# A change to a kernel

A Trainium2 kernel in raw Bass. Each change is traced through the code before it is run; then its result is given, and at the end why.

## The inputs

From the reference program:

~~~python
kernel_name = 'mk_macaron_d1_jaxref_r8_8bfac5'
~~~

The reference program's inputs, by name, type and shape:

~~~text
L0_attn_x: float32 [2, 1024, 128]
L0_attn_W_attn: float32 [128, 384]
L0_attn_b_attn: float32 [384]
L0_attn_W_proj: float32 [128, 128]
L0_attn_b_proj: float32 [128]
L0_attn_score_gain: float32 []
L0_ffn_gate_w: float32 [128, 8]
L0_ffn_gate_bias: float32 [8]
L0_ffn_w_gate: float32 [8, 128, 64]
L0_ffn_w_up: float32 [8, 128, 64]
L0_ffn_w_down: float32 [8, 64, 128]
L0_ffn_sw_gate: float32 [128, 128]
L0_ffn_sw_up: float32 [128, 128]
L0_ffn_sw_down: float32 [128, 128]
~~~

## The kernel

This version passes the check below. Parts that the changes do not touch are left out, as marked.

~~~python
from contextlib import ExitStack
import concourse.bass as bass
from concourse import mybir
F32 = mybir.dt.float32
BF16 = mybir.dt.bfloat16
ALU = mybir.AluOpType
ACT = mybir.ActivationFunctionType
P = 128
B, T, C = 2, 1024, 128
N_HEAD = 16
D = C // N_HEAD
N = B * T
NT = N // P
SPAN = 512
NSPAN = N // SPAN
TPS = SPAN // P
E, I = 8, 64
NCH = E * I // P
HCH = NCH + 1
EPS = 1e-5
PARTS = 3
KROWS = PARTS * PARTS * D
G = 4
NQUAD = B * N_HEAD // G
QPB = NQUAD // B
NB = T // P
ROUNDS = [(0, None), (1, 7), (2, 6), (3, 5), (4, None)]
NR = len(ROUNDS)
STEPS = NR * G
PAIR = 2
HB = B * N_HEAD
QUARTERS = P // HB
QT = T // QUARTERS
HEAD_ROW = [N_HEAD, 0]
def width(block):
    return T - block * P
def tile_blocks(r):
    main, extra = ROUNDS[r]
    out = [(main, main * P, main * P)]
    if extra is not None:
        out.append((extra, 0, extra * P))
    return out
def tile_low(r):
    main, extra = ROUNDS[r]
    return 0 if extra is not None else main * P
def bank_pieces(lo, hi):
    return [(a, b) for a, b in ((lo, min(hi, SPAN)), (max(lo, SPAN), hi)) if a < b]
def upper_by_vector(r, g):
    return g % 2 == 1
def square_by_gpsimd(r, g):
    return g < 3
class Chain:
    def __init__(self, engine, sem):
        self.engine, self.sem, self.n = engine, sem, 0
    def __call__(self, instruction):
        self.n += 1
        instruction.then_inc(self.sem, 1)
        self.engine.wait_ge(self.sem, self.n)
def build(nc, x_in, w_attn, b_attn, w_proj, b_proj, score_gain, gate_w, gate_bias,
          w_gate, w_up, w_down, sw_gate, sw_up, sw_down, out):
    ctx = ExitStack()
    with ctx:
        def sb(name, shape, dt=F32):
            return ctx.enter_context(nc.sbuf_tensor(name, shape, dt))
        def sem(name):
            return ctx.enter_context(nc.semaphore(name))
        m = type("Memory", (), {})()
        m.X = sb("X", [P, NT, C])
        m.xnT = sb("xnT", [P, N])
        m.WG = sb("WG", [P, HCH * P])
        m.WU = sb("WU", [P, HCH * P])
        m.WD = sb("WD", [P, HCH, C])
        m.WA = sb("WA", [P, 3 * C])
        m.WP = sb("WP", [P, C])
        m.gw = sb("gw", [P, 32])
        m.gb = sb("gb", [P, E])
        m.bqk = sb("bqk", [P, 2])
        m.bv = sb("bv", [P, C])
        m.bp = sb("bp", [P, C])
        m.gain = sb("gain", [P, 1])
        m.ginv = sb("ginv", [P, 1])
        m.ident = sb("ident", [P, P])
        m.identb = sb("identb", [P, P], BF16)
        m.sel = sb("sel", [P, NCH * P], BF16)
        m.ones_rows = sb("ones_rows", [P, 32])
        m.V = sb("V", [P, NQUAD, NB, G * D])
        m.upper = sb("upper", [P, NB, (B + 2) * N_HEAD])
        m.den = [sb(f"den{i}", [P, QT]) for i in range(B)]
        m.low = [sb(f"low{i}", [P, QT]) for i in range(B)]
        m.stats = sb("stats", [P, NT, 6])
        m.mv = sb("mv", [P, NT, 2])
        m.eps = sb("eps", [P, 1])
        m.table = sb("table", [P, 1])
        m.spread = sb("spread", [P, QUARTERS, B, N_HEAD * D])
        m.Q = [sb(f"Q{i}", [P, G, T], BF16) for i in range(2)]
        m.K = [sb(f"K{i}", [P, G, T], BF16) for i in range(2)]
        m.masks = sb("masks", [P, NR - 1, T], BF16)
        m.Vq = sb("Vq", [P, NB, G, 32])
        m.arena = sb("arena", [P, 29 * 1024])
        m.psum = [ctx.enter_context(nc.psum_tensor(f"bank{i}", [P, 2 * SPAN], F32)) for i in range(4)]
        q_dram = nc.dram_tensor("q_parts", [B * N_HEAD, PARTS * D, T], BF16, kind="Internal").ap()
        k_dram = nc.dram_tensor("k_parts", [B * N_HEAD, PARTS * D, T], BF16, kind="Internal").ap()
        att_dram = nc.dram_tensor("att", [B * N_HEAD, 4, D, T], F32, kind="Internal").ap()
        m.gate_loaded = sem("gate_loaded")
        m.weights_loaded = sem("weights_loaded")
        m.parts_stored = sem("parts_stored")
        m.qk_loaded = [sem("qk_loaded0"), sem("qk_loaded1")]
        load_and_constants(nc, m, sem, x_in, w_attn, b_attn, w_proj, b_proj, score_gain, gate_w,
                           gate_bias, w_gate, w_up, w_down, sw_gate, sw_up, sw_down)
        ffn(nc, m, sem, "f1", attention_constants)
        store_rest = project_qkv(nc, m, sem, q_dram, k_dram)
        attention(nc, m, sem, q_dram, k_dram, att_dram, store_rest)
        ffn(nc, m, sem, "f2", None, out)
class Arena:
    def __init__(self, m, at=0):
        self.flat, self.at = m.arena, at
    def take(self, n, dt=F32):
        words = n if dt == F32 else n // 2
        view = self.flat[:, self.at:self.at + words]
        self.at += words
        assert self.at <= self.flat.shape[1], self.at
        return view if dt == F32 else view.bitcast(dt)
WEIGHT_DMAS = 13
def load_and_constants(nc, m, sem, x_in, w_attn, b_attn, w_proj, b_proj, score_gain, gate_w,
                       gate_bias, w_gate, w_up, w_down, sw_gate, sw_up, sw_down):
    x_loaded, made = [sem(f"x_loaded{i}") for i in range(NSPAN)], sem("constants_made")
    gw_zeroed, stats_ready = sem("gw_zeroed"), sem("x_stats")
    x_v = x_in.rearrange("b (n p) c -> p (b n) c", p=P)
    row = lambda v: v.rearrange("(a n) -> a n", a=1)
    with nc.Block() as block:
        @block.sync
        def _(sp):
            for i in range(NSPAN):
                t = slice(i * TPS, (i + 1) * TPS)
                sp.dma_start(m.X[:, t, :], x_v[:, t, :]).then_inc(x_loaded[i], 16)
            sp.wait_ge(x_loaded[NSPAN - 2], 16)
            sp.dma_start(m.WU[:, 0:E * I].rearrange("h (e i) -> h e i", e=E),
                         w_up.rearrange("e h i -> h e i")).then_inc(m.weights_loaded, 16)
            sp.dma_start(m.WD[:, 0:NCH, :], w_down.rearrange("(c e) i h -> (e i) c h", e=E // NCH))\
                .then_inc(m.weights_loaded, 16)
            sp.dma_start(m.WD[:, NCH, :], sw_down).then_inc(m.weights_loaded, 16)
            sp.dma_start(m.WU[:, E * I:], sw_up).then_inc(m.weights_loaded, 16)
        @block.scalar
        def _(act):
            act.wait_ge(gw_zeroed, 1)
            act.dma_start(m.gw[:, 0:E], gate_w).then_inc(m.gate_loaded, 16)
            act.dma_start(m.gb[:, :], row(gate_bias).to_broadcast([P, E])).then_inc(m.gate_loaded, 16)
            act.wait_ge(made, 1)
            nc.scalar.activation(m.table[:, :], m.eps[:, :], ACT.Sqrt)
            act.wait_ge(x_loaded[NSPAN - 2], 16)
            act.dma_start(m.WG[:, 0:E * I].rearrange("h (e i) -> h e i", e=E),
                          w_gate.rearrange("e h i -> h e i")).then_inc(m.weights_loaded, 16)
            act.dma_start(m.WG[:, E * I:], sw_gate).then_inc(m.weights_loaded, 16)
            act.dma_start(m.WA[:, :], w_attn).then_inc(m.weights_loaded, 16)
            act.dma_start(m.WP[:, :], w_proj).then_inc(m.weights_loaded, 16)
            for n in range(2):
                act.dma_start(m.bqk[:, n:n + 1], b_attn[n * C:(n + 1) * C].rearrange("(p a) -> p a", a=1))\
                    .then_inc(m.weights_loaded, 16)
            act.dma_start(m.bv[:, :], row(b_attn[2 * C:3 * C]).to_broadcast([P, C])).then_inc(m.weights_loaded, 16)
            act.dma_start(m.bp[:, :], row(b_proj).to_broadcast([P, C])).then_inc(m.weights_loaded, 16)
            act.dma_start(m.gain[:, :], score_gain.to_broadcast([P, 1])).then_inc(m.weights_loaded, 16)
        @block.gpsimd
        def _(pool):
            nc.gpsimd.memset(m.gw[:, :], 0.0).then_inc(gw_zeroed, 1)
            nc.gpsimd.memset(m.eps[:, :], EPS).then_inc(made, 1)
            nc.gpsimd.memset(m.ident[:, :], 0.0).then_inc(made, 1)
            nc.gpsimd.memset(m.identb[:, :], 0.0).then_inc(made, 1)
            nc.gpsimd.memset(m.sel[:, :], 0.0).then_inc(made, 1)
            link = Chain(pool, made)
            link.n = 4
            for t in (m.ident, m.identb):
                pool.wait_ge(made, 4)
                link(nc.gpsimd.affine_select(out=t[:, :], in_=t[:, :], compare_op=ALU.not_equal, fill=1.0,
                                             base=0, pattern=[[-1, P]], channel_multiplier=1))
            for part in range(PARTS):
                link(nc.gpsimd.affine_select(out=m.sel[:, :], in_=m.sel[:, :], compare_op=ALU.not_equal,
                                             fill=1.0, base=-E * part, pattern=[[-1, E], [0, I]],
                                             channel_multiplier=1))
        @block.vector
        def _(dve):
            for i in range(NSPAN):
                dve.wait_ge(x_loaded[i], 16)
                span_stats(nc, m, i, stats_ready)
                span_moments(nc, m, dve, i, stats_ready)
def attention_constants(nc, m, sem, pool):
    zeroed, made = sem("operands_zeroed"), sem("attention_constants")
    for t in (*m.Q, *m.K):
        nc.gpsimd.memset(t[64:P, :, :].rearrange("p g t -> p (g t)").bitcast(F32), 0.0).then_inc(zeroed, 1)
    pool.wait_ge(zeroed, 4)
    nc.gpsimd.memset(m.ones_rows[:, :], 0.0).then_inc(made, 1)
    nc.gpsimd.memset(m.spread[:, :, :, :], 0.0).then_inc(made, 1)
    nc.gpsimd.memset(m.Vq[:, :, :, :], 0.0).then_inc(made, 1)
    nc.gpsimd.memset(m.masks[:, :, :], 1.0).then_inc(made, 1)
    nc.gpsimd.memset(m.upper[:, :, :], 0.0)
    for b in range(B):
        nc.gpsimd.memset(m.den[b][:, :], 1.0)
        nc.gpsimd.memset(m.low[b][:, :], 0.0)
    link = Chain(pool, made)
    link.n = 4
    pool.wait_ge(made, 4)
    link(nc.gpsimd.memset(m.ones_rows[:, 2 * D:3 * D], 1.0))
    link(nc.gpsimd.memset(m.Vq[:, :, :, D:2 * D], 1.0))
    for n in range(QUARTERS):
        last = nc.gpsimd.affine_select(out=m.spread[:, n], in_=m.spread[:, n], compare_op=ALU.not_equal,
                                       fill=1.0, base=-HB * n - HEAD_ROW[0],
                                       pattern=[[HEAD_ROW[0] - HEAD_ROW[1], B], [-1, N_HEAD], [0, D]],
                                       channel_multiplier=1)
    for r in range(NR - 1):
        for blk, col, seq in tile_blocks(r):
            d = m.masks[:, r, col:col + P]
            last = nc.gpsimd.affine_select(out=d, in_=d, compare_op=ALU.is_ge, fill=0.0, base=0,
                                           pattern=[[1, P]], channel_multiplier=-1)
    link(last)
def span_stats(nc, m, i, stats_ready):
    for k in range(TPS):
        t = bass.ds(i * TPS + k, 1)
        last = nc.vector.bn_stats(m.stats[:, t, :].rearrange("p a k -> p (a k)"),
                                  m.X[:, t, :].rearrange("p a c -> p (a c)"))
    last.then_inc(stats_ready, 1)
def span_moments(nc, m, dve, i, stats_ready):
    dve.wait_ge(stats_ready, i + 1)
    for t in range(i * TPS, (i + 1) * TPS):
        nc.vector.bn_aggr(m.mv[:, t, :], m.stats[:, t, :])
def layer_norm(nc, m, sem, tag, a, banks):
    s = type("Norm", (), {})()
    s.xn = a.take(NT * C).rearrange("p (n c) -> p n c", n=NT)
    s.std = a.take(NT)
    s.rstd = a.take(NT)
    s.banks = banks
    s.std_ready, s.rstd_ready = sem(tag + "_std_ready"), sem(tag + "_rstd_ready")
    s.xn_ready, s.xt_ready, s.xnT_ready = sem(tag + "_xn_ready"), sem(tag + "_xt_ready"), sem(tag + "_xnT_ready")
    return s
def norm_vector(nc, m, s, dve):
    dve.wait_ge(s.std_ready, 1)
    nc.vector.reciprocal(s.rstd, s.std).then_inc(s.rstd_ready, 1)
    dve.wait_ge(s.rstd_ready, 1)
    for t in range(NT):
        nc.vector.tensor_scalar(s.xn[:, t, :], m.X[:, t, :], m.mv[:, t, 0:1], s.rstd[:, t:t + 1],
                                ALU.subtract, ALU.mult).then_inc(s.xn_ready, 1)
def norm_root(nc, m, s, act):
    nc.scalar.activation(s.std, m.mv[:, :, 1], ACT.Sqrt, bias=m.eps[:, 0:1]).then_inc(s.std_ready, 1)
def norm_take(nc, m, s, act, i):
    act.wait_ge(s.xt_ready, i + 1)
    nc.scalar.activation(m.xnT[:, i * SPAN:(i + 1) * SPAN], s.banks[i % 2], ACT.Copy).then_inc(s.xnT_ready, 1)
def norm_transpose(nc, m, s, pe, i):
    if i >= 2:
        pe.wait_ge(s.xnT_ready, i - 1)
    for k in range(TPS):
        t = i * TPS + k
        pe.wait_ge(s.xn_ready, t + 1)
        last = nc.tensor.transpose(s.banks[i % 2][:, k * P:(k + 1) * P], s.xn[:, t, :], m.ident[:, :])
    last.then_inc(s.xt_ready, 1)
def ffn(nc, m, sem, tag, beside=None, out=None):
# ... lines 254 to 262 left out
    wsum, winv = a.take(NT), a.take(NT)
    parts = a.take(NT * PARTS * E, BF16).rearrange("p (n k e) -> p n k e", n=NT, k=PARTS)
    wT = a.take(N, BF16)
    silu = a.take(2 * SPAN).rearrange("p (k n) -> p k n", k=2)
    hid = a.take(3 * SPAN).rearrange("p (k n) -> p k n", k=3)
    HID = [0, 1, 2, 0, 1]
    USED = [0, -1, 1, 2, 3]
# ... lines 270 to 286 left out
    with nc.Block() as block:
        @block.tensor
        def _(pe):
            def down(i, c, first):
                if c == NCH:
                    pe.wait_ge(prod_ready, i * HCH + HCH)
                else:
                    pe.wait_ge(hid_ready, i * NCH + c + 1)
                if c == 0 and not first:
                    pe.wait_ge(y_ready, i)
                mm = nc.tensor.matmul(down_ps, m.WD[:, c, :], hid[:, HID[c], :], start=(c == 0), stop=(c == NCH))
                if c == NCH:
                    mm.then_inc(down_done, 1)
            def turn_back(n):
                pe.wait_ge(y_ready, n)
                for k in range(TPS):
                    last = nc.tensor.transpose(back_ps[:, k * P:(k + 1) * P], yT[:, k * P:(k + 1) * P], m.ident[:, :])
                last.then_inc(yt_ready, 1)
            def products(i, c, again):
                x = m.xnT[:, bass.ds(i * SPAN, SPAN)]
                if again:
                    pe.wait_ge(silu_ready, i * HCH + USED[c])
                nc.tensor.matmul(gate_ps[c % 2], m.WG[:, c * P:(c + 1) * P], x, start=True, stop=True)\
                    .then_inc(gate_ready, 1)
                if again:
                    pe.wait_ge(prod_ready, i * HCH + USED[c])
                nc.tensor.matmul(up_ps[c % 2], m.WU[:, c * P:(c + 1) * P], x, start=True, stop=True)\
                    .then_inc(up_ready, 1)
            def spread(i, c, again):
                if again:
                    pe.wait_ge(hid_ready, i * NCH + (c - 1))
                nc.tensor.matmul(spread_ps[c % 2], m.sel[:, c * P:(c + 1) * P],
                                 wT[:, bass.ds(i * SPAN, SPAN)], start=True, stop=True)\
                    .then_inc(spread_ready, 1)
            def turn_weights(j):
                for k in range(TPS):
                    last = nc.tensor.transpose(wt_ps[32 * j:32 * j + PARTS * E, k * P:(k + 1) * P],
                                               parts[:, j * TPS + k, :, :].rearrange("p k e -> p (k e)"), m.identb[:, :])
                last.then_inc(wt_ready, 1)
            def span(i, first):
                for c in range(HCH):
# ... lines 328 to 330 left out
                    if c < NCH:
                        spread(i, c, again)
                    if first and c == 3:
                        pe.wait_ge(parts_ready, 2)
                        for j in range(1, NSPAN):
# ... lines 336 to 338 left out
                    elif not first:
                        down(i - 1, NCH, False)
                    if c == 1 and not first:
                        turn_back(i)
            for i in range(NSPAN):
                norm_transpose(nc, m, s, pe, i)
            for i in range(NSPAN):
                pe.wait_ge(s.xnT_ready, i + 1)
                if tag == "f1" and i == 0:
                    pe.wait_ge(m.gate_loaded, 16 * 2)
                last = nc.tensor.matmul(logit_ps[32 * i:32 * (i + 1), :], m.gw[:, :],
# ... lines 350 to 369 left out
        def _(act):
# ... lines 371 to 376 left out
            def take_out(n):
                act.wait_ge(down_done, n)
                nc.scalar.activation(yT, down_ps, ACT.Copy, scale=0.5).then_inc(y_ready, 1)
            def take_weights(j):
                act.wait_ge(wt_ready, j + 1)
                nc.scalar.activation(wT[0:PARTS * E, j * SPAN:(j + 1) * SPAN], wt_ps[32 * j:32 * j + PARTS * E, 0:SPAN],
                                     ACT.Copy).then_inc(wT_ready, 1)
            def span(i, first):
                for c in range(HCH):
                    if first and c == 2:
                        act.wait_ge(wT_zeroed, 1)
                        take_weights(0)
                    if first and c == 4:
                        for j in range(1, NSPAN):
                            take_weights(j)
# ... lines 392 to 394 left out
                    nc.scalar.activation(silu[:, c % 2, :], gate_ps[c % 2], ACT.Silu).then_inc(silu_ready, 1)
                    if c == 0 and not first:
                        take_out(i)
            span(0, True)
# ... lines 399 to 405 left out
            def _(sp):
                out_v = out.rearrange("b (n p) c -> p (b n) c", p=P)
                for i in range(NSPAN):
                    t = slice(i * TPS, (i + 1) * TPS)
                    sp.wait_ge(x_added, i + 1)
                    sp.dma_start(out_v[:, t, :], m.X[:, t, :]).then_inc(stored, 16)
                sp.wait_ge(stored, 16 * NSPAN)
        @block.gpsimd
        def _(pool):
            nc.gpsimd.memset(wT.bitcast(F32), 0.0).then_inc(wT_zeroed, 1)
            if beside is not None:
                pool.wait_ge(wT_zeroed, 1)
                beside(nc, m, sem, pool)
        @block.vector
        def _(dve):
# ... lines 421 to 430 left out
            def count_better(v, won, rank, n):
                for d in range(1, n):
                    nc.vector.tensor_tensor(won[:, :, d:n, d - 1], v[:, :, 0:n - d], v[:, :, d:n], ALU.is_ge)
                    last = nc.vector.tensor_tensor(won[:, :, 0:d, d - 1], v[:, :, n - d:n], v[:, :, 0:d], ALU.is_gt)
                link(last)
                link(nc.vector.tensor_reduce(rank, won, mybir.AxisListType.X, ALU.add))
            def pick_groups(t):
                link(nc.vector.tensor_tensor(gsum[:, t], score[:, t, 0:E:2], score[:, t, 1:E:2], ALU.add))
                count_better(gsum[:, t], gwon[:, t], grank[:, t], E // 2)
                for k in range(2):
                    last = nc.vector.scalar_tensor_tensor(kept[:, t, k:E:2], grank[:, t], 2.0, score[:, t, k:E:2],
                                                          ALU.is_lt, ALU.mult)
                link(last)
            def pick_experts(t):
                count_better(kept[:, t], won[:, t], rank[:, t], E)
                link(nc.vector.scalar_tensor_tensor(weight[:, t], rank[:, t], 2.0, score[:, t], ALU.is_lt, ALU.mult))
            def weigh(t):
                link(nc.vector.tensor_reduce(wsum[:, t], weight[:, t], mybir.AxisListType.X, ALU.add))
                link(nc.vector.tensor_scalar(wsum[:, t], wsum[:, t], 1e-20, None, ALU.add))
                link(nc.vector.reciprocal(winv[:, t], wsum[:, t]))
                inv = winv[:, t].unsqueeze(2).to_broadcast([P, t.stop - t.start, E])
                link(nc.vector.scalar_tensor_tensor(weight[:, t], weight[:, t], 2.5, inv, ALU.mult, ALU.mult))
                link(nc.vector.tensor_copy(parts[:, t, 0, :], weight[:, t]))
                link(nc.vector.tensor_tensor(rest[:, t], weight[:, t], parts[:, t, 0, :], ALU.subtract))
                link(nc.vector.tensor_copy(parts[:, t, 1, :], rest[:, t]))
                nc.vector.tensor_tensor(parts[:, t, 2, :], rest[:, t], parts[:, t, 1, :], ALU.subtract)\
                    .then_inc(parts_ready, 1)
# ... lines 458 to 461 left out
            def add_to_x(n):
                dve.wait_ge(yt_ready, n)
                xs = m.X[:, bass.ds((n - 1) * TPS, TPS), :].rearrange("p n c -> p (n c)")
                nc.vector.tensor_tensor(xs, back_ps, xs, ALU.add).then_inc(x_added, 1)
                if out is None:
                    dve.wait_ge(x_added, n)
                    span_stats(nc, m, n - 1, stats_ready)
            def span(i, first):
                for c in range(HCH):
# ... lines 471 to 474 left out
                    if c < NCH:
                        dve.wait_ge(prod_ready, i * HCH + c + 1)
                        dve.wait_ge(spread_ready, i * NCH + c + 1)
                        nc.vector.tensor_tensor(h, h, spread_ps[c % 2], ALU.mult).then_inc(hid_ready, 1)
                    if first and c == 0:
                        pick_groups(later)
                    if first and c == 1:
                        pick_experts(later)
                    if first and c == 2:
                        weigh(later)
                    if c == 2 and not first:
                        add_to_x(i)
            span(0, True)
# ... lines 488 to 495 left out
def load_quad(nc, m, sp, q_dram, k_dram, q, buf):
    rows = lambda v, lo, hi: v[bass.ds(q * G, G), lo * D:hi * D, :].rearrange("h r t -> r h t")
    for turn in range(PARTS):
        at = turn * PARTS
        sp.dma_start(m.Q[buf][at * D:(at + PARTS) * D, :, :], rows(q_dram, 0, PARTS)).then_inc(m.qk_loaded[buf], 16)
        for lo, hi in ((turn, PARTS), (0, turn)):
            if lo < hi:
                sp.dma_start(m.K[buf][at * D:(at + hi - lo) * D, :, :], rows(k_dram, lo, hi))\
                    .then_inc(m.qk_loaded[buf], 16)
                at += hi - lo
LOAD_DMAS = 3 * PARTS - 1
def project_qkv(nc, m, sem, q_dram, k_dram):
# ... lines 508 to 511 left out
    late = Arena(m, (2 + 1) * G * T + G * SPAN + 2 * G * T)
    parts = {w: [late.take(N, BF16) for _ in range(PARTS)] for w in "qk"}
    sign, neg, qbias = a.take(1), a.take(1), a.take(1)
    ksum, kmean = a.take(NSPAN), a.take(B)
# ... lines 516 to 522 left out
    of = lambda v, b: v[:, b * T:(b + 1) * T]
    def store_parts(sp, b, h0, h1, done):
        for n, ready in enumerate((high, middle, low)):
            for w, dram in (("q", q_dram), ("k", k_dram)):
                sp.wait_ge(ready[w], b + 1)
                rows = dram[b * N_HEAD + h0:b * N_HEAD + h1, n * D:(n + 1) * D, :]
                sp.dma_start(rows, of(parts[w][n], b)[h0 * D:h1 * D, :]).then_inc(done, 16)
    with nc.Block() as block:
        @block.tensor
        def _(pe):
            def project(w, b, rows, read):
                n = "qk".index(w)
                for i in range(spb * b, spb * (b + 1)):
                    if b:
                        pe.wait_ge(*read)
                    nc.tensor.matmul(banks[2 * n + i % spb], m.WA[:, n * C:(n + 1) * C],
                                     m.xnT[:, i * SPAN:(i + 1) * SPAN], start=True, stop=True).then_inc(rows, 1)
            def values(b):
                for i in range(spb * b, spb * (b + 1)):
                    if b:
                        pe.wait_ge(v_out, i - spb + 1)
                    for k in range(TPS):
                        t = i * TPS + k
                        last = nc.tensor.matmul(banks[4 + i % spb][:, k * P:(k + 1) * P],
                                                m.xnT[:, t * P:(t + 1) * P], m.WA[:, 2 * C:], start=True, stop=True)
                    last.then_inc(v_rows, 1)
# ... lines 549 to 560 left out
            def q_full(b):
                for i in range(spb * b, spb * (b + 1)):
                    act.wait_ge(q_rows, i + 1)
                    nc.scalar.activation(full["q"][:, i * SPAN:(i + 1) * SPAN], banks[i % spb], ACT.Identity,
                                         bias=qbias[:, 0:1], scale=sign[:, 0:1]).then_inc(full_ready["q"], 1)
            def high_part(w, b):
                act.wait_ge(full_ready[w], spb * (b + 1) if w == "q" else b + 1)
                nc.scalar.activation(of(parts[w][0], b), of(full[w], b), ACT.Copy).then_inc(high[w], 1)
            def middle_part(w, b):
                act.wait_ge(rest_ready[w], b + 1)
                nc.scalar.activation(of(parts[w][1], b), of(rest[w], b), ACT.Copy).then_inc(middle[w], 1)
# ... lines 572 to 586 left out
        def rest_part(e, w, b):
            e_wait, op = e
            e_wait(high[w], b + 1)
            op(of(rest[w], b), of(full[w], b), of(parts[w][0], b), ALU.subtract).then_inc(rest_ready[w], 1)
        def low_part(e, w, b):
            e_wait, op = e
            e_wait(middle[w], b + 1)
            op(of(parts[w][2], b), of(rest[w], b), of(parts[w][1], b), ALU.subtract).then_inc(low[w], 1)
# ... lines 595 to 602 left out
            def k_full(b):
                for i in range(spb * b, spb * (b + 1)):
                    dve.wait_ge(k_rows, i + 1)
                    nc.vector.tensor_scalar(full["k"][:, i * SPAN:(i + 1) * SPAN], banks[2 + i % spb], m.bqk[:, 1:2],
                                            0.0, ALU.add, ALU.add, accum_out=ksum[:, i:i + 1]).then_inc(k_done, 1)
                dve.wait_ge(k_done, spb * (b + 1))
                link(nc.vector.tensor_tensor(kmean[:, b:b + 1], ksum[:, spb * b:spb * b + 1],
                                             ksum[:, spb * b + 1:spb * b + 2], ALU.add))
                link(nc.vector.tensor_scalar(kmean[:, b:b + 1], kmean[:, b:b + 1], -1.0 / T, None, ALU.mult))
                nc.vector.tensor_scalar(of(full["k"], b), of(full["k"], b), kmean[:, b:b + 1], None, ALU.add)\
                    .then_inc(full_ready["k"], 1)
            def v_full(b):
                for i in range(spb * b, spb * (b + 1)):
                    dve.wait_ge(v_rows, i + 1)
                    n0 = i * TPS % NB
                    qn = lambda v: v.rearrange("p n (q c) -> p q n c", q=QPB)
                    nc.vector.tensor_tensor(m.V[:, b * QPB:(b + 1) * QPB, n0:n0 + TPS, :],
                                            qn(banks[4 + i % spb].rearrange("p (n c) -> p n c", n=TPS)),
                                            qn(m.bv[:, :].unsqueeze(1).to_broadcast([P, TPS, C])),
                                            ALU.add).then_inc(v_out, 1)
            e = (dve.wait_ge, nc.vector.tensor_tensor)
            k_full(0)
            rest_part(e, "q", 0)
            rest_part(e, "k", 0)
            low_part(e, "q", 0)
            low_part(e, "k", 0)
            v_full(0)
            k_full(1)
            rest_part(e, "k", 1)
            v_full(1)
            low_part(e, "k", 1)
        @block.gpsimd
        def _(pool):
            pool.wait_ge(s.xn_ready, NT)
            nc.gpsimd.tensor_tensor(m.X[:, :, :], m.X[:, :, :], m.bp[:, :].unsqueeze(1).to_broadcast([P, NT, C]),
                                    ALU.add)
            rest_part((pool.wait_ge, nc.gpsimd.tensor_tensor), "q", 1)
            low_part((pool.wait_ge, nc.gpsimd.tensor_tensor), "q", 1)
        @block.sync
        def _(sp):
            store_parts(sp, 0, 0, G, quad0_stored)
            sp.wait_ge(quad0_stored, 16 * 2 * PARTS)
            load_quad(nc, m, sp, q_dram, k_dram, 0, 0)
    def store_rest(sp):
        store_parts(sp, 0, G, N_HEAD, m.parts_stored)
        store_parts(sp, 1, 0, N_HEAD, m.parts_stored)
    return store_rest
def attention(nc, m, sem, q_dram, k_dram, att_dram, store_rest):
    a = Arena(m)
    Q, K, masks, Vq = m.Q, m.K, m.masks, m.Vq
    wide_tile = lambda: a.take(G * T).rearrange("p (g t) -> p g t", g=G)
    half_tile = lambda: a.take(G * SPAN).rearrange("p (g t) -> p g t", g=G)
    relus, powers = [wide_tile() for _ in range(2)], [wide_tile() for _ in range(NR - 1)] + [half_tile()]
    relus = [relus[0], relus[1], relus[0], relus[1], half_tile()]
    Y = lambda r, g: relus[r][:, g, :]
    Z = lambda r, g: powers[r][:, g, :]
    off = lambda r: SPAN if r == NR - 1 else 0
    sums = a.take(T)
    tiles = m.psum[0:3]
    acc = m.psum[3]
    lower_ready, upper_ready = sem("lower_ready"), sem("upper_ready")
    relu_done, square_done = sem("relu_done"), sem("square_done")
    upper_v, upper_a = sem("upper_summed_vector"), sem("upper_summed_scalar")
    fourth_p, fourth_a = sem("fourth_gpsimd"), sem("fourth_scalar")
    sums_out, sums_stored = sem("sums_out"), sem("sums_stored")
    power_summed, relu_summed = sem("power_round_summed"), sem("relu_round_summed")
    sums_free = sem("sums_free")
    vq_ready = sem("vq_ready")
    merge = Merge(nc, m, sem)
    steps = [(r, g) for r in range(NR) for g in range(G)]
    count = lambda who, upto, inclusive=True: sum(who(r, g) for r, g in steps[:steps.index(upto) + inclusive])
    all_of = lambda who: sum(who(r, g) for r, g in steps)
    by_v, by_a = upper_by_vector, lambda r, g: not upper_by_vector(r, g)
    sq_p, sq_a = square_by_gpsimd, lambda r, g: not square_by_gpsimd(r, g)
    NV, NA, NP4, NA4 = all_of(by_v), all_of(by_a), all_of(sq_p), all_of(sq_a)
    order = []
    for r, g in steps:
        order += [("both", r, g)] if r == NR - 1 else [("lower", r, g), ("upper", r, g)]
    assert len(order) % 3 == 0
    slot = {}
    for n, (kind, r, g) in enumerate(order):
        for k in ("lower", "upper") if kind == "both" else (kind,):
            slot[k, r, g] = n % 3
    def quads(engine, body):
        body(0, 0, 1)
        with engine.Fori(0, NQUAD // 2 - 1) as pair:
            body(2 * pair + 1, 1, pair + 1)
            body(2 * pair + 2, 0, pair + 2)
        body(NQUAD - 1, 1, NQUAD // 2)
    first_quad = lambda q: isinstance(q, int) and q == 0
    last_quad = lambda q: isinstance(q, int) and q == NQUAD - 1
    with nc.Block() as block:
        @block.sync
        def _(sp):
            def store(n):
                sp.wait_ge(sums_out, n)
                for g in range(G):
                    head = att_dram[bass.ds((n - 1) * G + g, 1)].rearrange("h k d t -> (h k d) t")
                    sp.dma_start(head, sums[32 * g:32 * (g + 1), :]).then_inc(sums_stored, 16)
                sp.wait_ge(sums_stored, 16 * G * n)
                sp.sem_inc(sums_free, 1)
            def body(q, buf, nth):
                if not last_quad(q):
                    if not first_quad(q):
                        sp.wait_ge(upper_ready, q * STEPS)
                    load_quad(nc, m, sp, q_dram, k_dram, q + 1, 1 - buf)
                if not first_quad(q):
                    store(q)
            sp.sem_inc(sums_free, 1)
            sp.wait_ge(m.qk_loaded[0], 16 * LOAD_DMAS)
            store_rest(sp)
            sp.wait_ge(m.parts_stored, 16 * 4 * PARTS)
            quads(sp, body)
            merge.load(sp, att_dram)
            sp.wait_ge(sums_out, NQUAD)
            merge.load_last_quad(sp, sums)
        @block.tensor
        def _(pe):
            def wait_tile(q, r, g, kind):
                n = next(i for i, (k, rr, gg) in enumerate(order) if (rr, gg) == (r, g) and k in (kind, "both"))
                back = n - 3
                if back < 0 and first_quad(q):
                    return
                k, rr, gg = order[back]
                qq = q - 1 if back < 0 else q
                at = (rr, gg)
                if k in ("lower", "both"):
                    pe.wait_ge(relu_done, qq * STEPS + steps.index(at) + 1)
                if k in ("upper", "both"):
                    if by_v(*at):
                        pe.wait_ge(upper_v, qq * NV + count(by_v, at))
                    else:
                        pe.wait_ge(upper_a, qq * NA + count(by_a, at))
            def fill(q, par, r, g, kind):
                left, right = (K, Q) if kind == "lower" else (Q, K)
                bank = tiles[slot[kind, r, g]]
                shift = -SPAN if (r == NR - 1 and kind == "upper") else 0
                for blk, col, seq in tile_blocks(r):
                    for lo, hi in bank_pieces(col, col + width(blk)):
                        s0 = seq + lo - col
                        last = nc.tensor.matmul(bank[:, lo + shift:hi + shift], left[par][:, g, blk * P:(blk + 1) * P],
                                                right[par][:, g, s0:s0 + hi - lo], start=True, stop=True)
                last.then_inc(lower_ready if kind == "lower" else upper_ready, 1)
            def pieces(q, what, r):
                skip = P if what == "relu" else 0
                cut = [(blk, lo, hi, seq - col) for blk, col, seq in tile_blocks(r)
                       for lo, hi in bank_pieces(col + skip, col + width(blk))]
                return [(q, what, r, n == 0, n == len(cut) - 1, *c) for n, c in enumerate(cut)]
            def add_piece(q, what, r, first, last, blk, lo, hi, to_seq):
                if first and what == "relu":
                    pe.wait_ge(relu_done, q * STEPS + (r + 1) * G)
                    if r == 0 and not first_quad(q):
                        pe.wait_ge(sums_out, q)
                if first and what == "power":
                    pe.wait_ge(fourth_p, q * NP4 + count(sq_p, (r, G - 1)))
                    pe.wait_ge(fourth_a, q * NA4 + count(sq_a, (r, G - 1)))
                    if r == 0:
                        pe.wait_ge(vq_ready, q + 1)
                s0 = lo + to_seq
                start = what == "relu" and r == 0
                stop = what == "power" and (r == NR - 1 or (r == NR - 2 and s0 < SPAN))
                for g in range(G):
                    src = (Z if what == "power" else Y)(r, g)[:, lo - off(r):hi - off(r)]
                    w = Vq[:, blk, g, :] if what == "power" else m.ones_rows[:, :]
                    mm = nc.tensor.matmul(acc[32 * g:32 * (g + 1), s0:s0 + hi - lo], w, src, start=start,
                                          stop=stop, skip_group_check=True)
                if last:
                    mm.then_inc(relu_summed if what == "relu" else power_summed, 1)
            def plan(q, r):
                last = [] if first_quad(q) else [q - 1]
                some = lambda quad, what, rr: [x for p in quad for x in pieces(p, what, rr)]
                if r == 1:
                    return [some(last, "power", 4), [], some([q], "relu", 0), []]
                work = {0: some(last, "relu", 3) + some(last, "power", 3) + some(last, "relu", 4),
                        2: some([q], "power", 0) + some([q], "relu", 1),
                        3: some([q], "power", 1) + some([q], "relu", 2),
                        4: some([q], "power", 2)}[r]
                return [work[g * len(work) // G:(g + 1) * len(work) // G] for g in range(G)]
            def body(q, buf, nth):
                pe.wait_ge(m.qk_loaded[buf], nth * (16 * LOAD_DMAS))
                for r, g in steps:
                    for kind in ("lower", "upper"):
                        if kind == "lower" or r < NR - 1:
                            wait_tile(q, r, g, kind)
                        fill(q, buf, r, g, kind)
                    for piece in plan(q, r)[g]:
                        add_piece(*piece)
            quads(pe, body)
            for what, r in (("relu", 3), ("power", 3)):
                for piece in pieces(NQUAD - 1, what, r):
                    add_piece(*piece)
            pe.wait_ge(relu_done, NQUAD * STEPS)
            pe.wait_ge(upper_v, NQUAD * NV)
            pe.wait_ge(upper_a, NQUAD * NA)
            merge.turn_upper(pe)
            for what in ("relu", "power"):
                for piece in pieces(NQUAD - 1, what, 4):
                    add_piece(*piece)
            merge.tensor(pe, sums_out, NQUAD)
        @block.vector
        def _(dve):
            def body(q, buf, nth):
                for r, g in steps:
                    lo, hi = tile_low(r), T
                    before = {0: -3, 1: -2, 2: 0, 3: 1, 4: -1}[r]
                    if r in (2, 3) or not first_quad(q):
                        dve.wait_ge(relu_summed, q * NR + before + 1)
                        dve.wait_ge(square_done, q * (STEPS // PAIR) + (before * G + g) // PAIR + 1)
                    dve.wait_ge(lower_ready, q * STEPS + r * G + g + 1)
                    mask = masks[:, 0, 0:SPAN] if r == NR - 1 else masks[:, r, lo:hi]
                    nc.vector.scalar_tensor_tensor(Y(r, g)[:, lo - off(r):hi - off(r)],
                                                   tiles[slot["lower", r, g]][:, lo:hi], 0.0, mask,
                                                   ALU.max, ALU.mult).then_inc(relu_done, 1)
                    if by_v(r, g):
                        dve.wait_ge(upper_ready, q * STEPS + r * G + g + 1)
                        shift = -SPAN if r == NR - 1 else 0
                        for blk, col, seq in tile_blocks(r):
                            src = tiles[slot["upper", r, g]][:, col + shift:col + width(blk) + shift]
                            last = nc.vector.tensor_scalar(src, src, 0.0, 0.0, ALU.max, ALU.add,
                                                           accum_out=m.upper[:, blk, bass.ds(q * G + g + N_HEAD, 1)])
                        last.then_inc(upper_v, 1)
            quads(dve, body)
            merge.vector(dve)
        @block.scalar
        def _(act):
            def evacuate(n):
                act.wait_ge(power_summed, n * NR)
                act.wait_ge(sums_free, n)
                nc.scalar.activation(sums, acc[:, :], ACT.Copy).then_inc(sums_out, 1)
            def body(q, buf, nth):
                for r, g in steps:
                    if (r, g) == (1, 1) and not first_quad(q):
                        evacuate(q)
                    n = q * STEPS + r * G + g + 1
                    if by_a(r, g):
                        act.wait_ge(upper_ready, n)
                        shift = -SPAN if r == NR - 1 else 0
                        for blk, col, seq in tile_blocks(r):
                            src = tiles[slot["upper", r, g]][:, col + shift:col + width(blk) + shift]
                            last = nc.scalar.activation(src, src, ACT.Relu,
                                                        accum_out=m.upper[:, blk, bass.ds(q * G + g + N_HEAD, 1)])
                        last.then_inc(upper_a, 1)
                    if g % PAIR < PAIR - 1:
                        continue
                    lo, hi = tile_low(r) - off(r), T - off(r)
                    pair = slice(g - PAIR + 1, g + 1)
                    if not first_quad(q):
                        act.wait_ge(power_summed, (q - 1) * NR + r + 1)
                    elif (r, g) == (NR - 2, PAIR - 1):
                        act.wait_ge(m.parts_stored, 16 * 4 * PARTS)
                    act.wait_ge(relu_done, n)
                    nc.scalar.activation(powers[r][:, pair, lo:hi], relus[r][:, pair, lo:hi], ACT.Square)\
                        .then_inc(square_done, 1)
                    for h in range(g - PAIR + 1, g + 1):
                        if sq_a(r, h):
                            act.wait_ge(square_done, q * (STEPS // PAIR) + (r * G + g) // PAIR + 1)
                            z = Z(r, h)[:, lo:hi]
                            nc.scalar.activation(z, z, ACT.Square).then_inc(fourth_a, 1)
            quads(act, body)
            evacuate(NQUAD)
            nc.scalar.activation(m.table[:, :], m.eps[:, :], ACT.Sqrt)
        @block.gpsimd
        def _(pool):
            def copy_v(q):
                src = m.V[:, bass.ds(q, 1), :, :].rearrange("p q n (g d) -> p (q n) g d", g=G)
                nc.gpsimd.tensor_copy(Vq[:, :, :, 0:D], src).then_inc(vq_ready, 1)
            def body(q, buf, nth):
                for r, g in steps:
                    if (r, g) == (1, 0) and not first_quad(q):
                        pool.wait_ge(power_summed, q * NR)
                        copy_v(q)
                    if sq_p(r, g):
                        pool.wait_ge(square_done, q * (STEPS // PAIR) + (r * G + g) // PAIR + 1)
                        lo = tile_low(r) - off(r)
                        hi = T - off(r)
                        z = Z(r, g)[:, lo:hi]
                        nc.gpsimd.tensor_tensor(z, z, z, ALU.mult).then_inc(fourth_p, 1)
            copy_v(0)
            quads(pool, body)
class Merge:
    def __init__(self, nc, m, sem):
        self.nc, self.m = nc, m
        self.num = m.xnT
        self.num_loaded = [sem("num_loaded0"), sem("num_loaded1")]
        self.dmas = [2 * QUARTERS + 1, 4 * QUARTERS + 1 + G]
        self.upper_t, self.rden_ready, self.spread_ready = sem("upper_t"), sem("rden_ready"), sem("rden_spread")
        self.chain, self.att_ready, self.proj_ready = sem("merge_chain"), sem("att_ready"), sem("proj_ready")
        self.x_added, self.stats_ready = sem("attention_added"), sem("attention_stats")
        self.upper_ps = [m.psum[0][:, b * QT:(b + 1) * QT] for b in range(B)]
        self.spread_ps = [m.psum[1], m.psum[3]]
        self.proj_ps = [m.psum[2][:, 0:SPAN], m.psum[2][:, SPAN:], m.psum[0][:, SPAN:], m.psum[1][:, 0:SPAN]]
    def load(self, sp, att_dram):
        m = self.m
        for b in range(B):
            heads = N_HEAD if b < B - 1 else N_HEAD - G
            v = att_dram[b * N_HEAD:b * N_HEAD + heads]
            for k, dst in ((2, m.low[b]), (1, m.den[b])):
                for n in range(QUARTERS):
                    row = n * HB + HEAD_ROW[b]
                    sp.dma_start(dst[row:row + heads, :], v[:, k, 0, n * QT:(n + 1) * QT])\
                        .then_inc(self.num_loaded[b], 16)
            sp.dma_start(self.num[0:heads * D, b * T:(b + 1) * T], v[:, 0, :, :]).then_inc(self.num_loaded[b], 16)
    def load_last_quad(self, sp, sums):
        m = self.m
        b, first = B - 1, N_HEAD - G
        for k, dst in ((2, m.low[b]), (1, m.den[b])):
            for n in range(QUARTERS):
                row = n * HB + HEAD_ROW[b] + first
                sp.dma_start(dst[row:row + G, :], sums[k * D:P:32, n * QT:(n + 1) * QT])\
                    .then_inc(self.num_loaded[b], 16)
        for g in range(G):
            at = (first + g) * D
            sp.dma_start(self.num[at:at + D, b * T:], sums[32 * g:32 * g + D, :]).then_inc(self.num_loaded[b], 16)
    def turn_upper(self, pe):
        nc, m = self.nc, self.m
        per = NB // QUARTERS
        for b in range(B):
            for i in range(NB):
                n, k = i // per, i % per
                last = nc.tensor.matmul(self.upper_ps[b][n * HB:(n + 1) * HB, k * P:(k + 1) * P],
                                        m.upper[:, i, b * HB:(b + 1) * HB], m.ident[:, :], start=True, stop=True)
        last.then_inc(self.upper_t, 1)
    def tensor(self, pe, sums_out, last_sums):
        nc, m = self.nc, self.m
        for b in range(B):
            pe.wait_ge(self.rden_ready, b + 1)
            if b == B - 1:
                pe.wait_ge(sums_out, last_sums)
            for n in range(QUARTERS):
                last = nc.tensor.matmul(self.spread_ps[b][:, n * QT:(n + 1) * QT], m.spread[:, n, b, :], m.den[b][:, :],
                                        start=True, stop=True)
                if n % 2 == 1:
                    last.then_inc(self.spread_ready, 1)
            for i in range(b * NSPAN // B, (b + 1) * NSPAN // B):
                pe.wait_ge(self.att_ready, i + 1)
                for k in range(TPS):
                    t = i * TPS + k
                    last = nc.tensor.matmul(self.proj_ps[i][:, k * P:(k + 1) * P], self.num[:, t * P:(t + 1) * P],
                                            m.WP[:, :], start=True, stop=True)
                last.then_inc(self.proj_ready, 1)
    def vector(self, dve):
        nc, m = self.nc, self.m
        link = Chain(dve, self.chain)
        def invert(b):
            mad = m.low[b][:, :]
            dve.wait_ge(self.num_loaded[b], 16 * self.dmas[b])
            link(nc.vector.tensor_tensor(mad, self.upper_ps[b], mad, ALU.add))
            link(nc.vector.tensor_scalar(mad, mad, 2.0 / T, 1e-6, ALU.mult, ALU.add))
            link(nc.vector.tensor_scalar(mad, mad, m.ginv[:, 0:1], None, ALU.mult))
            link(nc.vector.tensor_tensor(mad, mad, mad, ALU.mult))
            link(nc.vector.tensor_tensor(mad, mad, mad, ALU.mult))
            den = m.den[b][:, :]
            link(nc.vector.scalar_tensor_tensor(den, mad, 1e-6, den, ALU.mult, ALU.add))
            nc.vector.reciprocal(den, den).then_inc(self.rden_ready, 1)
        def divide(i):
            dve.wait_ge(self.spread_ready, i + 1)
            sl = slice(i * SPAN, (i + 1) * SPAN)
            rd = self.spread_ps[i // 2][:, (i % 2) * SPAN:(i % 2 + 1) * SPAN]
            nc.vector.tensor_tensor(self.num[:, sl], self.num[:, sl], rd, ALU.mult).then_inc(self.att_ready, 1)
        def add_to_x(i):
            dve.wait_ge(self.proj_ready, i + 1)
            xs = m.X[:, i * TPS:(i + 1) * TPS, :].rearrange("p n c -> p (n c)")
            nc.vector.tensor_tensor(xs, self.proj_ps[i], xs, ALU.add).then_inc(self.x_added, 1)
            dve.wait_ge(self.x_added, i + 1)
            span_stats(nc, m, i, self.stats_ready)
            span_moments(nc, m, dve, i, self.stats_ready)
        link(nc.vector.reciprocal(m.ginv[:, :], m.gain[:, :]))
        dve.wait_ge(self.upper_t, 1)
        invert(0)
        divide(0)
        divide(1)
        add_to_x(0)
        invert(1)
        add_to_x(1)
        divide(2)
        divide(3)
        add_to_x(2)
        add_to_x(3)
_INS = ['L0_attn_x', 'L0_attn_W_attn', 'L0_attn_b_attn', 'L0_attn_W_proj', 'L0_attn_b_proj', 'L0_attn_score_gain',
        'L0_ffn_gate_w', 'L0_ffn_gate_bias', 'L0_ffn_w_gate', 'L0_ffn_w_up', 'L0_ffn_w_down', 'L0_ffn_sw_gate',
        'L0_ffn_sw_up', 'L0_ffn_sw_down']
def kernel(**inputs):
    import numpy as np
    import concourse.bacc as bacc
    from concourse.bass_utils import run_bass_kernel_spmd
    nc = bacc.Bacc("TRN2", target_bir_lowering=False, num_devices=1)
    arrays, args = {}, []
    for name in _INS:
        a = np.ascontiguousarray(inputs[name])
        if a.ndim == 0:
            a = a.reshape(1, 1)
        arrays[f"in_{name}"] = a
        args.append(nc.dram_tensor(f"in_{name}", a.shape, mybir.dt.from_np(a.dtype), kind="ExternalInput").ap())
    out = nc.dram_tensor("out_x", (B, T, C), F32, kind="ExternalOutput").ap()
    build(nc, *args, out)
    r = run_bass_kernel_spmd(nc, [arrays], core_ids=[0])
    return r.results[0]["out_x"]
~~~

## The check

Each version is built for the chip and then run in the instruction-level simulator with its race detector on. The run must end, and the outputs must be finite and agree with the reference within bounds. A version can fail by a data race, a semaphore race, a deadlock, NaN or inf, wrong values, a read of memory that it has not written, or a refusal by the build. The simulator fills memory that was never written with NaN and refuses most reads of bytes that still belong to an earlier tile.

## Change 1, to the kernel above

~~~diff
--- before.py
+++ after.py
@@ -46,7 +46,7 @@
 def bank_pieces(lo, hi):
     return [(a, b) for a, b in ((lo, min(hi, SPAN)), (max(lo, SPAN), hi)) if a < b]
 def upper_by_vector(r, g):
-    return g % 2 == 1
+    return g % 2 == 0
 def square_by_gpsimd(r, g):
     return g < 3
 class Chain:
~~~

### Trace

1. One hunk: `return g % 2 == 1` becomes `return g % 2 == 0`. It touches the engine choice for every "upper" tile (PSUM `tiles[0..2]`), the semaphores `upper_v` and `upper_a`, the columns of `m.upper` each engine writes through `accum_out`, and the predicates `by_v`, `by_a`, `NV`, `NA`.

2. Do totals and thresholds still agree? Each of 5 rounds has g=0..3, so vector takes g=0,2 (NV=10) and scalar g=1,3 (NA=10). `wait_tile` uses the same `by_v(*at)` and `count`. Upper (0,0) makes `upper_v` 1, (0,1) makes `upper_a` 1, and (3,3) makes `upper_a` 8. At the end `upper_v` and `upper_a` reach NQUAD*10 = 80, which PE awaits before `turn_upper`. Each semaphore has one producer engine.

3. Are the tiles still guarded on reuse? `order` has 32+4=36 entries, slot n%3.
   - Step s<16: lower n=2s looks back to upper of s-2; upper n=2s+1 looks back to lower of s-1. Example: lower (1,1) is n=10, back 7, upper (0,3); it waits `upper_a` q*10+2, which scalar posts.
   - (4,0) is n=32, back 29, upper (3,2): `upper_v` q*10+8, vector's eighth.
   - (4,3) is n=35, back 32, "both" (4,0): `relu_done` and `upper_v` q*10+9.
   - Next quad (0,0) lower, back -3, is (4,1): `relu_done` and `upper_a` (q-1)*10+9. 
   Every refill waits for the engine that now reads.

4. Could vector and scalar collide in a bank? Lower and upper tiles occupy different slots for r<4. For r=4 they share a tensor, but lower reads columns 512..1023 and upper, with shift -512, reads 0..511. Each half is one 2 KiB bank, and the Trainium skill's PSUM page names different banks as clean. PE fills the upper half only before `upper_ready`; the lower fill is in the other bank. No collision arises.

5. Does moving scalar's upper work behind `evacuate(q)` at (1,1) form a cycle? Scalar there awaits `power_summed` q*5, posted by `plan(q,1)[0]`, after fills of (1,0). Those fills need upper (0,2), now vector's, and lower (0,3), also vector's. Vector in round 0 awaits `relu_summed` q*5-2, posted in `plan(q-1,3)`. PE's `sums_out` wait is in `plan(q,1)[2]`, after fills (1,1) and (1,2); those need upper (0,3), lower (1,0), upper (1,0), lower (1,1), none of which needs upper (1,1). Upper (1,1) is first needed at lower (1,3), n=14, back 11. Scalar can evacuate by then, and `sums_free` q needs only the earlier store. Closed.

6. Do scalar's other waits hold up its new uppers? In quad 0, upper (3,1) precedes the `parts_stored` wait; upper (3,3) follows it, but the 12 stores come from SP without attention progress. In later quads the (3,1) square awaits `power_summed` (q-1)*5+4, posted in `plan(q,0)`, and the (4,1) square awaits (q-1)*5+5, posted in `plan(q,1)[0]`. Both lie earlier in PE's stream. `relu_done` n depends on vector reaching the same step.

7. Can vector block at an even g? (2,0) awaits `relu_summed` q*5+1, from `plan(q,1)[2..3]`, needing evacuation, shown reachable. (3,0) awaits q*5+2, from `plan(q,2)`; its round 0 powers need fourth powers from scalar (0,3), before evacuation. Vector then awaits `upper_ready` for its own step; that fill needs only lower of s-1 for s<16, already posted. No cycle.

8. Are operands and writers valid? Vector's `tensor_scalar` and scalar's `Relu` both write fp32 PSUM in place, legal on both engines. Both write column `q*G+g+N_HEAD` of `m.upper`, once per block and head; the preceding zeroing belongs to the constants pass in the earlier block. The two formulas give the same max-with-zero and sum. The last-instruction increments stand after two blocks on FIFO engines.

9. The relu and power buffers keep their guards: `relu_summed`, `square_done`, `power_summed`, `fourth_p` and `fourth_a` do not use `by_v`. `turn_upper` still overwrites `psum[0]` only after all three final waits.

10. The omitted lines in `project_qkv` and the feed-forward `span` do not decide the swap. The riskiest new access is scalar's upper (1,1) behind the evacuation; it is closed by PE needing that tile only at lower (1,3), after `plan(q,1)[0]` has posted. The forecast is a pass.

Verdict before the run: it passes the check (chance of passing: 96 in 100).

### Result

The version failed with a data race.

~~~text
RaceCondition: Single-core race (core 0)
WRITE(arena) without proper synchronization with prior op READ(arena) that updates parts_stored to 64, but this WRITE only waited on parts_stored >= 0. The prior op is SDMA packets on HWDGE queue of SP (qSPDynamicHW) engines 0,1,2,3,4,5,6,7,8,9,10,11 (#25 on engine 0).
Prior Instruction I-1030 :  SP DMACopy wait:S[k_middle]>=1 out=[dt.bfloat16@k_parts_set+106496:[[24576, 12], [1024, 8], [1, 1024]]] in=[dt.bfloat16@arena_set+1953792:[[59392, 96], [1, 1], [1, 1024]]] queue=qSPDynamicHW mode=Copy oob_is_err=True cce_op=AluOpType.bypass single_packet=False ant_dge_precooked=False  update:S[parts_stored]+=16
Current Instruction I-2522 : DVE TensorScalarPtr wait:S[lower_ready]>=17 out=[dt.float32@arena_set+26624:[[29696, 128], [1, 512]]] in=[dt.float32@bank2_set+512:[[1024, 128], [1, 512]], 0, dt.bfloat16@masks_set:[[4096, 128], [1, 512]]] op0=AluOpType.max reverse0=False op1=AluOpType.mult reverse1=False apply_transpose=False is_tensor_scalar_addr=False is_scalar_tensor_tensor=True is_tensor_tensor_scan=False negate_second_output=False  update:S[relu_done]++1
~~~

## Trying a fix

The write is the vector engine's `Y(4, 0)` in quad 0 (`lower_ready` 17, arena word 26624). The read, at `parts_stored` 64, is `store_rest`'s fourth DMA, k middle: late parts start at 22528, so it lies at 22528+4*1024 = 26624. In quad 0 vector skips its `relu_summed` and `square_done` waits. Before, the fill of (4,0) awaited upper (3,2) from scalar, behind scalar's `parts_stored` wait at (3,1). `return g % 2 == 0` gives upper (3,2) to vector, while upper (3,1), which lower (3,3) awaits, precedes that wait. Vector therefore needs its own wait for 16*4*PARTS = 192 before (4,0); this keeps the swap. Scalar's writes to `powers[3]`, `powers[4]` and `sums` stay behind its wait; `relus[0]`, `relus[1]` and the earlier powers end below 22528.

~~~diff
--- before.py
+++ after.py
@@ -809,4 +809,6 @@
                         dve.wait_ge(relu_summed, q * NR + before + 1)
                         dve.wait_ge(square_done, q * (STEPS // PAIR) + (before * G + g) // PAIR + 1)
+                    elif (r, g) == (NR - 1, 0):
+                        dve.wait_ge(m.parts_stored, 16 * 4 * PARTS)
                     dve.wait_ge(lower_ready, q * STEPS + r * G + g + 1)
                     mask = masks[:, 0, 0:SPAN] if r == NR - 1 else masks[:, r, lo:hi]
~~~

The `elif` runs only in quad 0 and precedes all four writes to `relus[4]`, so all twelve stores have finished reading the late parts. Those stores give exactly 192 and depend on no attention work, so the new wait closes no cycle. Later quads follow in vector's own order and keep their waits. What remains is a second ordering that the old split supplied silently; the recounted buffers and tile guards show none. Chance of passing: 93 in 100.

The patched version passed the check.

The run confirms that `dve.wait_ge(m.parts_stored, 16 * 4 * PARTS)` closes the race with the swap kept; the patched version was not run on a chip. The patch cures the fault. Moving scalar's wait before upper (3,1) is another place, untested. "In quad 0 vector skips its `relu_summed` and `square_done` waits" is false for rounds 2 and 3, which take them.

## Why change 1 failed

The rule that decides the case is that bytes which a DMA still reads may be overwritten by a compute engine only once that engine is ordered after the DMA's completion, here by awaiting its completion count, directly or through a chain of waits. The race detector's message shows it for this pair, and the Trainium skill's DMA page makes the full completion semaphore the ordering. Before the change that chain ran from scalar's `parts_stored` wait through `upper_a` and PE's fill to vector. A chip could store overwritten k parts; not run.

The trace in hindsight. Step 9 went wrong: "The relu and power buffers keep their guards". It listed only semaphores that do not use `by_v` and left out `parts_stored`, whose effect on vector passed through `upper_a`. It assumed that the only earlier user of those words was attention itself.

The pieces were already on the page. Step 3 found that (4,0) looks back to upper (3,2), now `upper_v`. Step 6 placed upper (3,1) before the `parts_stored` wait, but asked only whether that wait could hang. Joining the two, and adding up `a.take` in `attention` against the offset of `late`, would have shown a write with no path from the stores. The wait added in the patched version supplies that path.

Step 10 repeated the miss: it called scalar's upper (1,1) behind the evacuation the riskiest access, while the one that raced was vector's write at (4,0). The slot, count and deadlock arithmetic in steps 2 to 7 holds on recount, except that `relu_summed` q*5+1 in step 7 comes from `plan(q,1)[2]` alone, since entry 3 of that list is empty; this does not alter its conclusion.

To carry over. When a change moves work from one engine to another, list the waits that stand before that work in the old engine's stream and check which later writes, on other engines, were ordered only through it, including writes over arena words that an earlier phase's DMAs still read.
